# Modulated transformer block: rotary multi-head attention and top-two expert MLP

A Trainium2 kernel in raw Bass, and a series of changes to it. Each change is traced through the code, then its result is given.

`prepare` computes the modulation, normalises each batch, projects q, k and v, and splits q and k into three bf16 parts that sp stores to scratch tensors in DRAM. sp loads those parts back as operand rows, double-buffered by group parity, and `attend` runs a maximum pass and an exponential pass over 16 groups of four heads, while routing for the first batches starts beside its last steps. `mix` takes routed token rows from `slots` in tiles of 128, applies the expert MLP, writes `y_slots` and gathers two rows per token back. Each engine has its own program inside a block, and hand-counted semaphores order them: a `Count` gives the value to wait for and, through `back`, the amount by which a loop lowers the semaphore again on each trip.

## The inputs

The reference program's inputs, by name, type and shape:

~~~text
L0_attn_x: float32 [4, 1024, 128]
L0_attn_Wq: float32 [128, 128]
L0_attn_Wk: float32 [128, 128]
L0_attn_Wv: float32 [128, 128]
L0_attn_Wo: float32 [128, 128]
L0_ffn_rw1: float32 [128, 128]
L0_ffn_rb1: float32 [128]
L0_ffn_rw2: float32 [128, 8]
L0_ffn_rb2: float32 [8]
L0_ffn_we1: float32 [8, 128, 512]
L0_ffn_be1: float32 [8, 512]
L0_ffn_we2: float32 [8, 512, 128]
L0_ffn_be2: float32 [8, 128]
L0_c: float32 [4, 128]
L0_wmod: float32 [128, 768]
~~~

## The kernel

This version passes the check below. Parts that the changes do not touch are left out, as marked.

~~~python
from contextlib import ExitStack
import concourse.bass as bass
import concourse.mybir as mybir
import numpy as np
F32 = mybir.dt.float32
BF16 = mybir.dt.bfloat16
I32 = mybir.dt.int32
ALU = mybir.AluOpType
ACT = mybir.ActivationFunctionType
AX = mybir.AxisListType
P = 128
B, S, D = 4, 1024, 128
HEADS, HD = 16, 8
NE, HID = 8, 512
NT = S // P
GH = 4
GROUPS = HEADS // GH
NG = B * GROUPS
GF = GH * HD
EPS = 1e-5
BANK = 512
TERMS = ((0, 0), (0, 1), (1, 0), (1, 1), (0, 2), (2, 0))
HALF_ROWS = 3 * HD
MAX_ROW = HALF_ROWS
STEPS = 16
PAIR = 2 * STEPS
LEAD = 8
UNITS = GH * NT
RING = 4
HC = HID // P
QUAD = 4
TILES_B = -(-(2 * S // P + NE - 1) // QUAD) * QUAD
QUADS = TILES_B // QUAD
SLOTS_B = TILES_B * P
WRING = 4
QRING = 3
assert TILES_B % WRING == 0 and QUADS % QRING == 0
assert B == 4
class Count:
    def __init__(self):
        self.seen = 0
    def at(self, n):
        self.seen = max(self.seen, n)
        return n
    def more(self, n=1):
        return self.at(self.seen + n)
    def back(self, n=None):
        n = self.seen if n is None else n
        self.seen -= n
        return -n
def build(nc, t):
    with ExitStack() as ctx:
        def sb(name, shape, dt=F32):
            return ctx.enter_context(nc.sbuf_tensor(name, shape, dt))
        def scratch(name, shape, dt):
            return nc.dram_tensor(name, shape, dt, kind="Internal").ap()
        k = {
            "q_terms": scratch("q_terms", [NG, 2, len(TERMS) // 2, 2, HD, 2, S], BF16),
            "k_terms": scratch("k_terms", [NG, 2, len(TERMS) // 2, 2, HD, 2, S], BF16),
            "slots": scratch("slots", [B * SLOTS_B, D], F32),
            "y_slots": scratch("y_slots", [B * SLOTS_B, D], F32),
            "x": sb("x_sb", [P, B, NT, D]),
            "mod": sb("mod", [P, B, 6, D]),
            "ident": sb("ident", [P, P]),
            "ident16": sb("ident16", [P, P], BF16),
            "rsqrt_exp": sb("rsqrt_exp", [P, NT]),
            "wo": sb("wo", [P, D]), "rw1": sb("rw1", [P, D]), "rw2": sb("rw2", [P, NE]),
            "rb1": sb("rb1", [P, 1]), "rb2": sb("rb2", [P, NE]),
            "before": sb("before", [P, P]),
            "v": sb("v", [P, NG, NT, GF]),
            "ctx": sb("ctx", [P, NG, NT, GF]),
        }
        k["routing"] = routing(nc, ctx, k)
        with ExitStack() as operands:
            for name, blocks in (("q_max", 2), ("q_exp", 2), ("k_max", GH), ("k_exp", GH)):
                k[name] = [operands.enter_context(nc.sbuf_tensor(f"{name}{i}", [P, blocks, S], BF16))
                           for i in range(2)]
            k["v_grp"] = [operands.enter_context(nc.sbuf_tensor(f"v_grp{i}", [P, NT, GH, 32], F32))
                          for i in range(2)]
            for which in ("max", "exp"):
                k[f"in_{which}"] = [operands.enter_context(nc.semaphore(f"{which}_in{i}")) for i in range(2)]
            k["parts"] = [operands.enter_context(nc.sbuf_tensor(f"parts{i}", [P, 3, S], BF16)) for i in range(2)]
            for name in ("parts_ready", "parts_stored"):
                k[name] = operands.enter_context(nc.semaphore(name))
            prepare(nc, t, k)
            attend(nc, t, k)
        mix(nc, t, k)
LOADS = 8
def load_operands(sp, k, which, parity, group):
    q_of, k_of, loaded = (k[f"{name}_{which}"] for name in ("q", "k", "in"))
    for dst, src, blocks in ((q_of[parity], k["q_terms"], 1), (k_of[parity], k["k_terms"], 2)):
        for r in range(2):
            block = 2 * r * (blocks - 1)
            for half in range(2):
                row = 64 * r + 32 * half
                sp.dma_start(dst[row:row + HALF_ROWS, block:block + 2, :],
                             src[group, half, :, r].rearrange("t f u n -> t f (u n)")).then_inc(loaded[parity], 16)
def store_parts(sp, k, b):
    for qk, name in enumerate(("q_terms", "k_terms")):
        terms = k[name].rearrange("(b g) h t r f u n -> b h t g (r f u) n", b=B)
        sp.wait_ge(k["parts_ready"], qk + 1)
        for n, term in enumerate(TERMS):
            sp.dma_start(terms[b, n // 3, n % 3], k["parts"][qk][:, term[qk], :]).then_inc(k["parts_stored"], 16)
    sp.sem_inc(k["parts_ready"], -2)
def prepare(nc, t, k):
    with ExitStack() as ctx:
        def sb(name, shape, dt=F32):
            return ctx.enter_context(nc.sbuf_tensor(name, shape, dt))
        def sem(name):
            return ctx.enter_context(nc.semaphore(name))
        c_t = sb("c_t", [P, B])
        silu_c = sb("silu_c", [P, B])
        silu_cb = sb("silu_cb", [P, B, P])
        wmod = sb("wmod", [P, 6 * D])
        wq, wk, wv = sb("wq", [P, D]), sb("wk", [P, D]), sb("wv", [P, D])
        rope = sb("rope", [P, S])
        g_sign = sb("g_sign", [P, B * 2, D])
        g_size = sb("g_size", [P, B * 2, D])
        stats = sb("stats", [P, NT, 6])
        mean_var = sb("mean_var", [P, NT, 2])
        var_eps = sb("var_eps", [P, NT])
# ... lines 122 to 127 left out
        rest = [sb(f"rest{i}", [P, S]) for i in range(2)]
        parts, parts_stored = k["parts"], k["parts_stored"]
        CLEAR = 8
        CLEARS = B * SLOTS_B // (P * CLEAR)
        zero_rows = sb("zero_rows", [P, CLEAR * D])
        ps = [ctx.enter_context(nc.psum_tensor(f"prep{i}", [P, 2 * BANK], F32)) for i in range(4)]
# ... lines 134 to 138 left out
        zero_rows_ready = sem("zero_rows_ready")
        slots_cleared = sem("slots_cleared")
        later_consts_in = sem("later_consts_in")
        zeros_ready = sem("zeros_ready")
        silu_cb_ready = sem("silu_cb_ready")
        mod_ps_ready = sem("mod_ps_ready")
# ... lines 145 to 157 left out
        rot_ready = sem("rot_ready")
        part0_ready = sem("part0_ready")
        rest_ready = sem("rest_ready")
        part1_ready = sem("part1_ready")
        parts_ready = k["parts_ready"]
        block = ctx.enter_context(nc.Block())
        loads = [(c_t, t["c_t"]), (wmod, t["wmod"]), (wq, t["wq_t"]), (wk, t["wk_t"]), (wv, t["wv_t"]),
                 (rope, t["rope"])]
        later_loads = [(k["wo"], t["wo_t"]), (k["rw1"], t["rw1"]), (k["rw2"], t["rw2"]), (k["rb1"], t["rb1"]),
                       (k["rb2"], t["rb2"].to_broadcast([P, NE])), (k["before"], t["before"])]
        @block.sync
        def _(sp):
            for dst, src in loads:
                sp.dma_start(dst[:], src).then_inc(consts_in, 16)
            sp.dma_start(k["x"][:], t["x"].rearrange("b (t p) d -> p b t d", p=P)).then_inc(x_in, 16)
            for dst, src in later_loads:
                sp.dma_start(dst[:], src).then_inc(later_consts_in, 16)
            sp.wait_ge(zero_rows_ready, 1)
            for name in ("slots", "y_slots"):
                clear = k[name].rearrange("(n p r) d -> n p (r d)", p=P, r=CLEAR)
                for n in range(CLEARS):
                    sp.dma_start(clear[n], zero_rows[:]).then_inc(slots_cleared, 16)
            with sp.Fori(0, 2) as b:
                store_parts(sp, k, b)
            load_operands(sp, k, "max", 0, 0)
            sp.wait_ge(slots_cleared, 16 * 2 * CLEARS)
            with sp.Fori(2, B - 1) as b:
                store_parts(sp, k, b)
            sp.wait_ge(later_consts_in, 16 * len(later_loads))
        @block.gpsimd
        def _(pool):
            own = Count()
            pool.memset(zero_rows[:], 0.0).then_inc(zero_rows_ready, 1)
            pool.memset(k["rsqrt_exp"][:], -0.5).then_inc(pool_done, 1)
            pool.memset(k["ident"][:], 0.0).then_inc(pool_done, 1)
            pool.memset(k["ident16"][:], 0.0).then_inc(pool_done, 1)
            pool.wait_ge(pool_done, own.more(3))
            for m in ("ident", "ident16"):
                pool.affine_select(out=k[m][:], in_=k[m][:], compare_op=ALU.not_equal, fill=1.0, base=0,
                                   pattern=[[-1, P]], channel_multiplier=1).then_inc(ident_ready, 1)
            pool.sem_inc(pool_done, own.back())
            var, normed = Count(), Count()
            def norm_scale():
                pool.wait_ge(var_ready, var.more())
                pool.tensor_tensor(scale[:], var_eps[:], k["rsqrt_exp"][:], ALU.pow).then_inc(scale_ready, 1)
                pool.sem_inc(var_ready, var.back())
            pool.sem_inc(h_used, 1)
            def modulate(b):
                shape = [P, NT // 2, D]
                for half in range(2):
                    tiles = slice(half * NT // 2, (half + 1) * NT // 2)
                    pool.wait_ge(xn_ready, normed.more())
                    pool.tensor_tensor(xm[:, tiles], xn[:, tiles], k["mod"][:, b, 1, :].unsqueeze(1).to_broadcast(shape),
                                       ALU.mult).then_inc(pool_done, 1)
                    pool.wait_ge(pool_done, own.more())
                    if half == 0:
                        pool.wait_ge(h_used, 1)
                        pool.sem_inc(h_used, -1)
                    else:
                        pool.sem_inc(xn_used, 1)
                    pool.tensor_tensor(h[:, tiles], xm[:, tiles], k["mod"][:, b, 0, :].unsqueeze(1).to_broadcast(shape),
                                       ALU.add).then_inc(h_ready, 1)
                pool.sem_inc(xn_ready, normed.back(2))
                pool.sem_inc(pool_done, own.back(2))
            for i in range(2):
                for name in ("q_max", "q_exp", "k_max", "k_exp", "v_grp"):
                    pool.memset(k[name][i][:], 0.0).then_inc(zeros_ready, 1)
                if i == 0:
                    norm_scale()
            pool.wait_ge(mod_ready, 1)
            with pool.Fori(0, B - 1) as b:
                modulate(b)
                norm_scale()
            modulate(B - 1)
        @block.scalar
        def _(act):
            act.wait_ge(consts_in, 16 * len(loads))
            act.activation(silu_c[:], c_t[:], ACT.Silu).then_inc(silu_c_ready, 1)
            h_t_ps, v_ps = Count(), Count()
            rotated, rests, stored = Count(), Count(), Count()
            act.sem_inc(parts_stored, 16 * 2 * len(TERMS))
            with act.Fori(0, B) as b:
                for c in range(2):
                    act.wait_ge(h_t_ps_ready, h_t_ps.more())
                    act.copy(h_t[:, c * BANK:(c + 1) * BANK],
                             ps_t[:, c * BANK:(c + 1) * BANK]).then_inc(h_t_ready, 1)
                act.wait_ge(parts_stored, stored.more(16 * 2 * len(TERMS)))
                for qk in range(2):
                    act.wait_ge(rot_ready, rotated.more())
                    act.copy(parts[qk][:, 0, :], rot[qk][:]).then_inc(part0_ready, 1)
                for qk in range(2):
                    act.wait_ge(rest_ready, rests.more())
                    act.copy(parts[qk][:, 1, :], rest[qk][:]).then_inc(part1_ready, 1)
                act.wait_ge(v_ps_ready, v_ps.more())
                v_of = k["v"].rearrange("p (b g) t f -> p b g t f", b=B)
                act.copy(v_of[:, b], ps_v[:].rearrange("p (t g f) -> p g t f", t=NT, g=GROUPS))
                act.sem_inc(h_t_ps_ready, h_t_ps.back(2))
                act.sem_inc(parts_stored, stored.back(16 * 2 * len(TERMS)))
                act.sem_inc(rot_ready, rotated.back(2))
                act.sem_inc(rest_ready, rests.back(2))
                act.sem_inc(v_ps_ready, v_ps.back(1))
        @block.vector
        def _(dve):
            own, scaled = Count(), Count()
            def link(ins):
                ins.then_inc(dve_done, 1)
                dve.wait_ge(dve_done, own.more())
            def norm_variance(b):
                for i in range(NT):
                    dve.bn_stats(stats[:, i, :], k["x"][:, b, i, :]).then_inc(dve_done, 1)
                dve.wait_ge(dve_done, own.more(NT))
                for i in range(NT):
                    dve.bn_aggr(mean_var[:, i, :], stats[:, i, :]).then_inc(dve_done, 1)
                dve.wait_ge(dve_done, own.more(NT))
                dve.tensor_scalar(var_eps[:], mean_var[:, :, 1], EPS, None, ALU.add).then_inc(var_ready, 1)
            def norm_rows(b):
# ... lines 274 to 286 left out
            dve.wait_ge(silu_c_ready, 1)
            dve.tensor_copy(silu_cb[:], silu_c[:].unsqueeze(2).to_broadcast([P, B, P])).then_inc(silu_cb_ready, 1)
            norm_rows(0)
            mod = k["mod"][:].rearrange("p b s d -> p (b s d)")
# ... lines 291 to 305 left out
            dve.sem_inc(dve_done, own.back())
            dve.wait_ge(consts_in, 16 * len(loads))
            qk_ps = Count()
            part0, part1 = Count(), Count()
            def split(b, norm_next):
                if norm_next:
                    norm_variance(b + 1)
                    norm_rows(b + 1)
                for qk in range(2):
                    dve.wait_ge(qk_ps_ready, qk_ps.more())
                    dve.tensor_tensor(rot[qk][:], ps[1 + qk][:], rope[:], ALU.mult).then_inc(rot_ready, 1)
                for qk in range(2):
                    dve.wait_ge(part0_ready, part0.more())
                    dve.tensor_tensor(rest[qk][:], rot[qk][:], parts[qk][:, 0, :],
                                      ALU.subtract).then_inc(rest_ready, 1)
                for qk in range(2):
                    dve.wait_ge(part1_ready, part1.more())
                    dve.tensor_tensor(parts[qk][:, 2, :], rest[qk][:], parts[qk][:, 1, :],
                                      ALU.subtract).then_inc(parts_ready, 1)
                dve.sem_inc(qk_ps_ready, qk_ps.back())
                dve.sem_inc(part0_ready, part0.back())
                dve.sem_inc(part1_ready, part1.back())
            dve.wait_ge(zeros_ready, 10)
            for i in range(2):
                dve.memset(k["v_grp"][i][:, :, :, HD:HD + 1], 1.0)
                for r in range(2):
                    dve.memset(k["k_exp"][i][64 * r:64 * r + 32, 2 * r:2 * r + 2, :], 1.0)
            with dve.Fori(0, B - 1) as b:
                split(b, True)
            split(B - 1, False)
        @block.tensor
        def _(pe):
            pe.wait_ge(silu_cb_ready, 1)
            pe.wait_ge(consts_in, 16 * len(loads))
            for b in range(B):
                for half in range(2):
                    ins = pe.matmul(ps[b][:, half * BANK:half * BANK + 3 * D], silu_cb[:, b, :],
                                    wmod[:, half * 3 * D:(half + 1) * 3 * D], start=True, stop=True)
                ins.then_inc(mod_ps_ready, 1)
            pe.wait_ge(ident_ready, 2)
            pe.wait_ge(mod_ready, 1)
            h_in, h_t_in = Count(), Count()
            with pe.Fori(0, B):
                for i in range(NT):
                    if i % 4 == 0:
                        pe.wait_ge(h_ready, h_in.more())
                    ins = pe.transpose(ps_t[:, i * P:(i + 1) * P], h[:, i, :], k["ident"][:])
                    if i % 4 == 3:
                        ins.then_inc(h_t_ps_ready, 1)
                pe.wait_ge(h_t_ready, h_t_in.more(2))
                for w, out in ((wq, ps_q), (wk, ps_k)):
                    for c in range(2):
                        ins = pe.matmul(out[:, c * BANK:(c + 1) * BANK], w[:], h_t[:, c * BANK:(c + 1) * BANK],
                                        start=True, stop=True)
                        if w is wq and c == 0:
                            ins.then_inc(h_used, 1)
                    ins.then_inc(qk_ps_ready, 1)
                for i in range(NT):
                    ins = pe.matmul(ps_v[:, i * P:(i + 1) * P], h_t[:, i * P:(i + 1) * P], wv[:],
                                    start=True, stop=True)
                ins.then_inc(v_ps_ready, 1)
                pe.sem_inc(h_ready, h_in.back(2))
                pe.sem_inc(h_t_ready, h_t_in.back(2))
def attend(nc, t, k):
    with ExitStack() as ctx:
        def sb(name, shape, dt=F32):
            return ctx.enter_context(nc.sbuf_tensor(name, shape, dt))
        def psum(name, shape, dt=F32):
            return ctx.enter_context(nc.psum_tensor(name, shape, dt))
        def sem(name):
            return ctx.enter_context(nc.semaphore(name))
# ... lines 377 to 405 left out
        ctx_ready = sem("ctx_ready")
        spare = [part[:].rearrange("p a s -> p (a s)").bitcast(F32)[:, 0:S] for part in k["parts"]]
        r = route_buffers(k["routing"], sb, "_attend", spare[0], spare[1].rearrange("p (t d) -> p t d", d=D))
        banks, early_banks = ((ps[:, 0:BANK], ps[:, BANK:]) for ps in ps_max)
        MAX_DONE = (UNITS - LEAD) // 2
        NTABLES = 3 + 2 * NE + TILES_B + B
        block = ctx.enter_context(nc.Block())
        PAIRS = NG // 2
        FIRST = 2
# ... lines 415 to 417 left out
        def units(s):
            return (UNITS + LEAD + 2 * s, UNITS + LEAD + 2 * s + 1)
        def chain_step(s):
            after = s + LEAD // 2 + 1
            return after // STEPS if after % STEPS == 0 else None
        @block.sync
        def _(sp):
            def load(which, parity, group):
                load_operands(sp, k, which, parity, group)
            def negated_rows(parity):
                for head in range(GH):
                    row = 64 * (head % 2) + MAX_ROW
                    sp.dma_start(q_exp[parity][row:row + 3, head // 2, :],
                                 neg_rows[parity][head * 3 * NT:(head + 1) * 3 * NT, :]).then_inc(rows_in[parity], 16)
            rows, used = Count(), Count()
            load("max", 1, 1)
            for g in range(2):
                load("exp", g, g)
            store_parts(sp, k, B - 1)
            sp.wait_ge(neg_rows_ready, rows.more())
            negated_rows(0)
            load("max", 0, 2)
            sp.wait_ge(k["parts_stored"], 16 * 2 * len(TERMS))
            sp.sem_inc(neg_rows_ready, rows.back())
            with sp.Fori(0, PAIRS - 1) as p:
                sp.wait_ge(neg_rows_ready, rows.more())
                negated_rows(1)
                load("max", 1, 2 * p + 3)
                sp.wait_ge(exp_operands_used, used.more())
                load("exp", 0, 2 * p + 2)
                sp.wait_ge(neg_rows_ready, rows.more())
                negated_rows(0)
                load("max", 0, (2 * p + 4) % NG)
                sp.wait_ge(exp_operands_used, used.more())
                load("exp", 1, 2 * p + 3)
                sp.sem_inc(neg_rows_ready, rows.back(2))
                sp.sem_inc(exp_operands_used, used.back(2))
            sp.wait_ge(neg_rows_ready, rows.more())
            negated_rows(1)
        @block.gpsimd
        def _(pool):
            def fill(parity, group):
                pool.tensor_copy(v_grp[parity][:, :, :, 0:HD].rearrange("p t h f -> p (t h) f"),
                                 k["v"][:, group].rearrange("p t (h f) -> p (t h) f", h=GH)).then_inc(v_ready, 1)
            for g in range(2):
                fill(g, g)
            pool.memset(r.ones[:], 1.0).then_inc(r.tables_ready, 1)
            pool.memset(r.both[:], 0.0).then_inc(r.tables_ready, 1)
            pool.memset(r.lower[:], 0.0).then_inc(r.tables_ready, 1)
            pool.wait_ge(r.tables_ready, 3)
            for e in range(NE):
                pool.memset(r.order[:, e:e + 1], float(NE - e)).then_inc(r.tables_ready, 1)
                pool.memset(r.lower[:, e, 0:max(e, 1)], float(e > 0)).then_inc(r.tables_ready, 1)
            for n in range(TILES_B):
                pool.memset(r.tile_no[:, n, :], float(n)).then_inc(r.tables_ready, 1)
            for b in range(B):
                pool.memset(r.slot_base[:, b, :], float(b * SLOTS_B)).then_inc(r.tables_ready, 1)
            used = Count()
            with pool.Fori(0, PAIRS - 1) as p:
                for g in range(2):
                    pool.wait_ge(v_used, used.more())
                    fill(g, 2 * p + 2 + g)
                pool.sem_inc(v_used, used.back(2))
            route = route_on_pool(pool, k, r, banks)
            route.norm_scale()
            route.update(0, r.h)
            route.norm_scale()
            route.scatter_start(0)
            route.scatter(0)
            route.scatter(1)
        @block.tensor
        def _(pe):
            maxima_in = [Count(), Count()]
# ... lines 491 to 495 left out
            def max_scores(n):
                head, tile = unit(n)
                g = n // UNITS
                if n % UNITS == 0:
                    pe.wait_ge(max_in[g % 2], maxima_in[g % 2].at(16 * LOADS * (g // 2 + 1)))
                if n >= 2:
                    pe.wait_ge(max_taken, taken.at(n - 1))
# ... lines 503 to 509 left out
            def scores(s, place):
                head, g, c, tile = place, s // STEPS, s // NT % 2, s % NT
                if s % STEPS == 0 and place == 0:
                    pe.wait_ge(exp_in[g % 2], exps_in[g % 2].at(16 * LOADS * (g // 2 + 1)))
                    pe.wait_ge(rows_in[g % 2], rows[g % 2].at(16 * GH * (g // 2 + 1)))
                n = GH * s + place
# ... lines 516 to 521 left out
            def add_ctx(s, signal_v):
                g, tile = s // STEPS, s % NT
                pe.wait_ge(probs_ready, probs_in.at(GH * (s + 1)))
                if s % STEPS == 0:
                    pe.wait_ge(v_ready, v_in.at(g + 1))
                if tile == 0 and s:
                    pe.wait_ge(ctx_t_ready, evacuated.at(s // NT))
                for place in range(GH):
                    head = place
                    ins = pe.matmul(ps_ctx[32 * head:32 * head + 32, :], v_grp[g % 2][:, tile, head, :],
                                    probs[:, s % RING, head, :], start=tile == 0, stop=tile == NT - 1)
                    if place == 0 and s % STEPS == STEPS - 1:
                        ins.then_inc(exp_operands_used, 1)
                    if place == 0 and signal_v:
                        ins.then_inc(v_used, 1)
                ins.then_inc(ctx_added, 1)
# ... lines 538 to 549 left out
            def step(s, last=False, signal_v=False):
                more_scores = not (last and s == PAIR - 1)
                more_units = not (last and units(s)[0] >= 2 * UNITS)
                if more_scores:
                    scores(s + 1, 0)
                    scores(s + 1, 1)
                if (g := chain_step(s - 2)) is not None and not (last and g == 2):
                    pe.wait_ge(ctx_ready, normed.at((s - 1) // NT + 1))
                    turn_negated(g)
# ... lines 559 to 562 left out
                if more_units:
                    max_scores(units(s)[0])
                    max_scores(units(s)[1])
                if s % NT == 0 and s:
                    turn_ctx(s // NT - 1)
                if last and s >= MAX_DONE:
                    route_step(s - MAX_DONE)
            route = route_on_pe(pe, k, r, banks)
# ... lines 571 to 600 left out
            with pe.Fori(0, PAIRS - 1):
# ... lines 602 to 609 left out
                for i in range(2):
                    pe.sem_inc(max_in[i], maxima_in[i].back(16 * LOADS))
                    pe.sem_inc(exp_in[i], exps_in[i].back(16 * LOADS))
                    pe.sem_inc(rows_in[i], rows[i].back(16 * GH))
            for s in range(FIRST, PAIR):
                step(s, last=True)
            turn_ctx(3)
            pe.wait_ge(max_in[0], maxima_in[0].more(16 * LOADS))
        @block.scalar
        def _(act):
            scores_in, added, turned = Count(), Count(), Count()
            def exps(s, evacuate=None):
                for place in range(GH):
                    if place == 2 and evacuate is not None:
                        copy_ctx(evacuate)
                    n = GH * s + place
                    act.wait_ge(scores_ready, scores_in.at(n + 1))
                    if s >= RING and place == 0:
                        act.wait_ge(ctx_added, added.at(s - RING + 1))
                    act.activation(probs[:, s % RING, place, :], ps_scores[n % 2][:], ACT.Exp,
                                   scale=float(HD) ** -0.5).then_inc(probs_ready, 1)
            def copy_ctx(chunk):
                act.wait_ge(ctx_added, added.at(NT * (chunk + 1)))
                act.copy(ctx_t[chunk % 2][:], ps_ctx[:]).then_inc(ctx_t_ready, 1)
            def copy_negated(g):
                act.wait_ge(neg_turned, turned.at(g + 1))
                act.copy(neg_rows[g % 2][:], ps_turn[:].bitcast(BF16)[0:GH * 3 * NT, 0:P]).then_inc(neg_rows_ready, 1)
            def step(s, last=False):
                if (g := chain_step(s - 2)) is not None and not (last and g == 2):
                    copy_negated(g)
                chunk = s // NT if s % NT == NT - 1 else None
                if last and s == PAIR - 1:
                    copy_ctx(chunk)
                else:
                    exps(s + 1, chunk)
                if last and s >= MAX_DONE - 1:
                    route_step(s - MAX_DONE)
            route = route_on_act(act, k, r, banks)
            def route_step(n):
                if n == -1:
                    route.ctx(0)
                if n == 1:
                    route.copy(r.ctx_t)
                if n == 2:
                    route.ctx(1)
                if n == 5:
                    route.copy(r.ctx_t, early_banks)
                if n == 8:
                    route.copy(r.h_t)
                if n == 10:
                    route.silu()
                    route.finish()
            copy_negated(0)
            exps(0)
            for s in range(FIRST):
                step(s)
            with act.Fori(0, PAIRS - 1):
                for s in range(FIRST, FIRST + PAIR):
                    step(s)
                act.sem_inc(scores_ready, scores_in.back(GH * PAIR))
                act.sem_inc(ctx_added, added.back(PAIR))
                act.sem_inc(neg_turned, turned.back(2))
            for s in range(FIRST, PAIR):
                step(s, last=True)
        @block.vector
        def _(dve):
            scored, own = Count(), Count()
# ... lines 677 to 696 left out
            def norm_ctx(chunk, pair):
                dve.wait_ge(ctx_turned, turned.at(chunk + 1))
                view = ps_turn[:].rearrange("p (t c) -> p t c", c=32)
                dve.reciprocal(inv_sum[:], view[:, :, HD]).then_inc(sums_inverted, 1)
                dve.wait_ge(sums_inverted, inverted.more())
                out = k["ctx"][:, 2 * pair + chunk // 2].rearrange("p (c t) (h f) -> p c (t h) f", c=2, h=GH)
                dve.tensor_tensor(out[:, chunk % 2], view[:, :, 0:HD],
                                  inv_sum[:].unsqueeze(2).to_broadcast([P, 4 * GH, HD]),
                                  ALU.mult).then_inc(ctx_ready, 1)
            def step(s, pair, last=False):
                more_units = not (last and units(s)[0] >= 2 * UNITS)
                if more_units:
                    take_max(units(s)[0])
                    take_max(units(s)[1])
                if s % NT == 1 and s > NT:
                    norm_ctx(s // NT - 1, pair)
                if (g := chain_step(s)) is not None and not (last and g == 2):
                    split_negated(g)
                if last and s >= MAX_DONE:
                    route_step(s - MAX_DONE)
            route = route_on_dve(dve, k, r, banks)
            def route_step(n):
# ... lines 719 to 738 left out
                if n == 12:
                    route.first_choice()
                    route.second_choice()
                    route.slots(0)
                if n == 13:
                    route.norm(1, 0)
# ... lines 745 to 771 left out
def routing(nc, ctx, k):
    def sb(name, shape, dt=F32):
        return ctx.enter_context(nc.sbuf_tensor(name, shape, dt))
    def sem(name):
        return ctx.enter_context(nc.semaphore(name))
# ... lines 777 to 790 left out
    r.top = [sb(f"top{i}", [P, NT]) for i in range(2)]
    r.first = [sb(f"first{i}", [P, NT]) for i in range(2)]
    r.gap, r.tanh_gap = sb("gap", [P, NT]), sb("tanh_gap", [P, NT])
    r.weight = sb("weight", [P, B, 2, NT])
# ... lines 795 to 830 left out
def route_buffers(r, sb, suffix, ctx_t=None, gated=None):
    r.ctx_s = sb(f"ctx_s{suffix}", [P, NT, GROUPS, GF])
    r.ctx_t = sb(f"route_ctx_t{suffix}", [P, S]) if ctx_t is None else ctx_t
    r.gated = sb(f"gated{suffix}", [P, NT, D]) if gated is None else gated
    r.xn = sb(f"route_xn{suffix}", [P, NT, D])
# ... lines 836 to 868 left out
def route_on_act(act, k, r, banks):
    turns, routed, gaps = Count(), Count(), Count()
    ctx_of = k["ctx"].rearrange("p (b g) t f -> p b t g f", b=B)
    def ctx(b):
        act.copy(r.ctx_s[:], ctx_of[:, b]).then_inc(r.ctx_s_ready, 1)
    def copy(dst, banks=banks):
        for c in range(2):
            act.wait_ge(r.turned, turns.more())
            act.copy(dst[:, c * BANK:(c + 1) * BANK], banks[c]).then_inc(r.copied, 1)
    def silu():
        for c in range(2):
# ... lines 880 to 899 left out
def route_on_dve(dve, k, r, banks):
    wide = [P, NT, NE]
    own, scaled, attn, logits_in, count_in, tanhs, updated, ps_read = (Count() for _ in range(8))
    def mod(b, i):
        return k["mod"][:, b, i, :].unsqueeze(1).to_broadcast([P, NT, D])
    def over_e(v):
        return v[:].unsqueeze(2).to_broadcast(wide)
    def link(ins):
        ins.then_inc(r.dve_done, 1)
        dve.wait_ge(r.dve_done, own.more())
# ... lines 910 to 916 left out
    def residual(b):
        link(dve.tensor_tensor(k["x"][:, b], k["x"][:, b], r.gated[:], ALU.add))
# ... lines 919 to 934 left out
    def modulate(b):
        link(dve.tensor_tensor(r.xm[:], r.xn[:], mod(b, 4), ALU.mult))
# ... lines 937 to 955 left out
    def second_choice():
        top(1)
        dve.tensor_tensor(r.both[:, 0:NT, :], r.chosen[0][:], r.chosen[1][:], ALU.add).then_inc(r.both_ready, 1)
        dve.tensor_tensor(r.gap[:], r.top[0][:], r.top[1][:], ALU.subtract).then_inc(r.gap_ready, 1)
    def slots(b):
        dve.wait_ge(r.counts_ready, count_in.more())
        count = banks[1][:, 0:(NT + 1) * NE].rearrange("p (t e) -> p t e", e=NE)
# ... lines 963 to 1028 left out
def route_on_pe(pe, k, r, banks):
    staged, copies, h_in, acts, chosen_in, frees = (Count() for _ in range(6))
    def turn(to, src):
        for i in range(NT):
            at = i * P % BANK
# ... lines 1034 to 1096 left out
def mix(nc, t, k):
    with ExitStack() as ctx:
        def sb(name, shape, dt=F32):
            return ctx.enter_context(nc.sbuf_tensor(name, shape, dt))
        def psum(name, shape, dt=F32):
            return ctx.enter_context(nc.psum_tensor(name, shape, dt))
        def sem(name):
            return ctx.enter_context(nc.semaphore(name))
# ... lines 1105 to 1149 left out
        def _(sp):
            for dst, src in up_loads:
                sp.dma_start(dst, src).then_inc(up_weights_in, 16)
            used, ready = Count(), Count()
            stored = Count()
            quad_in = k["slots"].rearrange("(b q s p) d -> b q p s d", b=B, s=QUAD, p=P)
            quad_out = k["y_slots"].rearrange("(b q s p) d -> b q p s d", b=B, s=QUAD, p=P)
            out = t["out"].rearrange("b (t p) d -> b p t d", p=P)
            def load(b, q):
                sp.wait_ge(slots_used, used.more())
                sp.dma_start(slots_in[q % QRING][:], quad_in[b, q]).then_inc(slots_loaded[q % QRING], 16)
            def load_first(b):
                sp.wait_ge(r.scattered, 16 * 2 * NT * (b + 1))
                for q in range(QRING - 1):
                    load(b, q)
            def body(b, more, finished):
                for q in range(QUADS):
                    if q + QRING - 1 < QUADS:
                        load(b, q + QRING - 1)
                    if q == QUADS - 1 and more:
                        load_first(b + 1)
                    sp.wait_ge(y_ready, ready.more())
                    sp.dma_start(quad_out[b, q], y[:, QUAD * q:QUAD * (q + 1), :]).then_inc(y_stored, 16)
                    if q in finished:
                        store_out(finished[q])
                sp.wait_ge(y_stored, stored.more(16 * QUADS))
                sp.sem_inc(y_free, 1)
                sp.sem_inc(y_landed, 1)
                sp.sem_inc(slots_used, used.back(QUADS))
                sp.sem_inc(y_ready, ready.back())
                sp.sem_inc(y_stored, stored.back())
            def store_out(b):
                for half in range(2):
                    tiles = slice(half * NT // 2, (half + 1) * NT // 2)
                    sp.wait_ge(out_ready, 2 * b + half + 1)
                    sp.dma_start(out[b, :, tiles], k["x"][:, b, tiles]).then_inc(out_stored, 16)
            sp.sem_inc(slots_used, QRING)
            sp.sem_inc(y_free, 1)
            load_first(0)
            for dst, src in down_loads:
                sp.dma_start(dst, src).then_inc(down_weights_in, 16)
            with sp.Fori(0, B - 2) as b:
                body(b, True, {})
            body(B - 2, True, {QUADS - 1: 0})
            body(B - 1, False, {2: 1, QUADS - 1: 2})
            store_out(B - 1)
            sp.wait_ge(out_stored, 16 * 2 * B)
        @block.gpsimd
        def _(pool):
            route = route_on_pool(pool, k, r, banks)
            def scatter_and_route(b):
                route.scatter_start(b)
                route.scatter(0)
                route.scatter(1)
                route.norm_scale()
                route.update(b + 1, r.h)
            def combine_gather(b):
                pool.wait_ge(y_landed, b + 1)
                if b:
                    pool.wait_ge(rows_used, b)
                pool.tensor_copy(slot_back[:], r.slot[:, b]).then_inc(slot_back_ready, 1)
                pool.wait_ge(slot_back_ready, b + 1)
                for i in range(NT):
                    for n in range(2):
                        pool.indirect_dma_start(rows[n][:, i, :], None, k["y_slots"],
                                                bass.IndirectOffsetOnAxis(slot_back[:, n, i:i + 1], axis=0)
                                                ).then_inc(gathered[2 * i // NT], 16)
            route.update(1, r.xm)
            pool.wait_ge(h_moved, 1)
            with pool.Fori(0, B - 2) as b:
                scatter_and_route(b + 1)
            route.scatter_start(B - 1)
            route.scatter(0)
            route.scatter(1)
            for b in range(B):
                combine_gather(b)
        @block.scalar
        def _(act):
            slots, ups = Count(), Count()
            route = route_on_act(act, k, r, banks)
            def turned_rows(n):
                act.wait_ge(slots_turned, slots.more())
                act.copy(slots_t[n % 2][:], ps_t[n % 2][:, 0:P]).then_inc(slots_t_ready, 1)
            def hidden(n):
                act.wait_ge(up_ready, ups.more())
                for c in range(HC):
                    ins = act.activation(hid[n % 2][:, c, :], ps_up[n % 2][:, c * P:(c + 1) * P], ACT.Silu,
                                         bias=w_tile[n % WRING][:, W_B1 + c:W_B1 + c + 1])
                ins.then_inc(hid_ready, 1)
            def body(b, more, routed):
                if routed:
                    route.ctx(b + 2)
                for n in range(TILES_B):
                    if n + 2 < TILES_B or more:
                        turned_rows((n + 2) % TILES_B)
                    if n + 1 < TILES_B or more:
                        hidden((n + 1) % TILES_B)
                    if routed and n == 1:
                        route.copy(r.ctx_t)
                    if routed and n == 13:
                        route.copy(r.h_t)
                    if routed and n == 15:
                        route.silu()
                    if routed and n == 20:
                        route.tanh()
                act.sem_inc(slots_turned, slots.back(TILES_B if more else None))
                act.sem_inc(up_ready, ups.back(TILES_B if more else None))
                if routed:
                    route.finish()
            route.tanh()
            route.copy(r.h_t)
            route.silu()
            route.tanh()
            act.wait_ge(r.scattered, 16 * 2 * NT)
            act.copy(r.h[:], r.xm[:]).then_inc(h_moved, 1)
            route.finish()
            turned_rows(0)
            turned_rows(1)
            hidden(0)
            with act.Fori(0, B - 2) as b:
                body(b, True, True)
            body(B - 2, True, False)
            body(B - 1, False, False)
        @block.vector
        def _(dve):
# ... lines 1275 to 1277 left out
            def expert_of(b, n):
                return dve.value_load(r.expert[0:1, b, n:n + 1], min_val=0, max_val=NE - 1)
            def copy_w(n, e):
                dve.tensor_copy(w_tile[n % WRING][:], w_all[:, e, :]).then_inc(w_ready, 1)
# ... lines 1282 to 1356 left out
            route.second_choice()
            dve.wait_ge(up_weights_in, 16 * len(up_loads))
            for n in range(WRING - 1):
                copy_w(n, expert_of(0, n))
# ... lines 1361 to 1373 left out
        def _(pe):
# ... lines 1375 to 1377 left out
            def turn_slots(n):
                q = n // QUAD
                if n % QUAD == 0:
                    pe.wait_ge(slots_loaded[q % QRING], loaded[q % QRING].more(16))
                ins = pe.transpose(ps_t[n % 2][:, 0:P], slots_in[q % QRING][:, n % QUAD, :], k["ident"][:])
                ins.then_inc(slots_turned, 1)
            def up(n):
                pe.wait_ge(w_ready, ws.more())
                pe.wait_ge(slots_t_ready, slots.more())
                for c in range(HC):
                    ins = pe.matmul(ps_up[n % 2][:, c * P:(c + 1) * P], w_tile[n % WRING][:, c * P:(c + 1) * P],
# ... lines 1389 to 1436 left out
            up(0)
            pe.wait_ge(down_weights_in, 16 * len(down_loads))
            with pe.Fori(0, B - 2) as b:
                body(b, True, True)
# ... lines 1441 to 1457 left out
def kernel(**inputs):
# ... lines 1459 to 1472 left out
    t = {name: nc.dram_tensor(f"in_{name}", a.shape, F32, kind="ExternalInput").ap() for name, a in arrays.items()}
    t["out"] = nc.dram_tensor("out", (B, S, D), F32, kind="ExternalOutput").ap()
# ... lines 1475 to 1477 left out
~~~

## The check

Each version is built for the chip and then run in the instruction-level simulator with its race detector on. The run must end, and the outputs must be finite and agree with the reference within bounds. A version can fail by a data race (a PSUM bank conflict among them), a semaphore race, a deadlock, NaN or inf, wrong values, a read of memory that it has not written, or a refusal by the build. The simulator fills memory that was never written with NaN and refuses most reads of bytes that still belong to an earlier tile.

## Change 1, to the kernel above

~~~diff
--- before.py
+++ after.py
@@ -325,7 +325,7 @@
                 dve.sem_inc(qk_ps_ready, qk_ps.back())
                 dve.sem_inc(part0_ready, part0.back())
                 dve.sem_inc(part1_ready, part1.back())
-            dve.wait_ge(zeros_ready, 10)
+            dve.wait_ge(zeros_ready, 2)
             for i in range(2):
                 dve.memset(k["v_grp"][i][:, :, :, HD:HD + 1], 1.0)
                 for r in range(2):
~~~

The Vector engine's wait on zeros_ready in prepare now asks for 2 instead of 10. Two things are to be checked: whether the gpsimd memsets of v_grp and k_exp have all completed before the Vector engine writes its ones into those buffers, and whether the zeroing of q_max and k_max is ordered before the DMAs of load_operands write into them.

Ten gpsimd memsets each add 1 to `zeros_ready`, in the order q_max, q_exp, k_max, k_exp, v_grp for index 0, then for index 1. A count of 2 vouches for `q_max[0]` and `q_exp[0]`. Pass 0 is followed by `norm_scale()`, whose signal covers that pass but not pass 1. From the start of pass 1 to `pool.wait_ge(mod_ready, 1)`, gpsimd raises nothing but `zeros_ready`. `v_grp[1]` is the tenth memset, so with i = 1 `dve.memset(k["v_grp"][i][:, :, :, HD:HD + 1], 1.0)` writes column 8 unordered against the zeroing of the same bytes. `k_exp[1]`, the ninth, is exposed too, but dve writes it after `v_grp[1]`.

sp's first load follows `store_parts`, hence `parts_ready`, which dve raises after `qk_ps_ready`. PE gets there through `h_ready` from `modulate`, behind all ten memsets. By the Trainium skill's GPSIMD Engine Reference, a core finishes its share of one instruction before starting the next, and completion needs all eight cores. The q_max and k_max zeroing is therefore ordered. The race is on the ones, which late zeros can erase.

Verdict: it fails with a data race.

Result: the version failed with a data race.

~~~text
RaceCondition: Single-core race (core 0)
WRITE(v_grp1) without proper synchronization with prior op WRITE(v_grp1) which is Pool instruction #22, but this WRITE is only synchronized with Pool instructions through #17.
Prior Instruction I-195 :  PL Memset out=[dt.float32@v_grp1_set:[[1024, 128], [1, 1024]]] mode=Const constant=0  update:S[zeros_ready]++1
Current Instruction I-349 : DVE Memset out=[dt.float32@v_grp1_set+8:[[1024, 128], [32, 32]]] mode=Const constant=1065353216 
~~~

## Change 2, to the kernel above

~~~diff
--- before.py
+++ after.py
@@ -19,7 +19,8 @@
 GF = GH * HD
 EPS = 1e-5
 BANK = 512
-TERMS = ((0, 0), (0, 1), (1, 0), (1, 1), (0, 2), (2, 0))
+TERMS = ((0, 0), (0, 1), (0, 2), (1, 0), (1, 1), (2, 0))
+PARTS = 3
 HALF_ROWS = 3 * HD
 MAX_ROW = HALF_ROWS
 STEPS = 16
@@ -55,8 +56,8 @@
         def scratch(name, shape, dt):
             return nc.dram_tensor(name, shape, dt, kind="Internal").ap()
         k = {
-            "q_terms": scratch("q_terms", [NG, 2, len(TERMS) // 2, 2, HD, 2, S], BF16),
-            "k_terms": scratch("k_terms", [NG, 2, len(TERMS) // 2, 2, HD, 2, S], BF16),
+            "q_parts": scratch("q_parts", [PARTS, NG, 2, HD, 2, S], BF16),
+            "k_parts": scratch("k_parts", [PARTS, NG, 2, HD, 2, S], BF16),
             "slots": scratch("slots", [B * SLOTS_B, D], F32),
             "y_slots": scratch("y_slots", [B * SLOTS_B, D], F32),
             "x": sb("x_sb", [P, B, NT, D]),
@@ -85,22 +86,31 @@
             prepare(nc, t, k)
             attend(nc, t, k)
         mix(nc, t, k)
-LOADS = 8
+RUNS = {"q": ((0, 0, 0), (1, 1), (2,)), "k": ((0, 1, 2), (0, 1), (0,))}
+LOADS = 2 * sum(len(runs) for runs in RUNS.values())
 def load_operands(sp, k, which, parity, group):
-    q_of, k_of, loaded = (k[f"{name}_{which}"] for name in ("q", "k", "in"))
-    for dst, src, blocks in ((q_of[parity], k["q_terms"], 1), (k_of[parity], k["k_terms"], 2)):
+    loaded = k[f"in_{which}"][parity]
+    for name, runs in RUNS.items():
+        dst = k[f"{name}_{which}"][parity]
+        parts = k[f"{name}_parts"].rearrange("c g r f u n -> g r c f (u n)")[group]
         for r in range(2):
-            block = 2 * r * (blocks - 1)
-            for half in range(2):
-                row = 64 * r + 32 * half
-                sp.dma_start(dst[row:row + HALF_ROWS, block:block + 2, :],
-                             src[group, half, :, r].rearrange("t f u n -> t f (u n)")).then_inc(loaded[parity], 16)
+            block = 2 * r if name == "k" else 0
+            term = 0
+            for run in runs:
+                row = 64 * r + 32 * (term // 3) + HD * (term % 3)
+                first, n = run[0], len(run)
+                if n > 1 and run[0] == run[1]:
+                    src = parts[r, first:first + 1].to_broadcast([n, HD, 2 * S])
+                else:
+                    src = parts[r, first:first + n]
+                sp.dma_start(dst[row:row + HD * n, block:block + 2, :], src).then_inc(loaded, 16)
+                term += n
 def store_parts(sp, k, b):
-    for qk, name in enumerate(("q_terms", "k_terms")):
-        terms = k[name].rearrange("(b g) h t r f u n -> b h t g (r f u) n", b=B)
+    for qk, name in enumerate(("q_parts", "k_parts")):
+        parts = k[name].rearrange("c (b g) r f u n -> b c (g r f u) n", b=B)
         sp.wait_ge(k["parts_ready"], qk + 1)
-        for n, term in enumerate(TERMS):
-            sp.dma_start(terms[b, n // 3, n % 3], k["parts"][qk][:, term[qk], :]).then_inc(k["parts_stored"], 16)
+        for c in range(PARTS):
+            sp.dma_start(parts[b, c], k["parts"][qk][:, c, :]).then_inc(k["parts_stored"], 16)
     sp.sem_inc(k["parts_ready"], -2)
 def prepare(nc, t, k):
     with ExitStack() as ctx:
@@ -173,13 +183,15 @@
             for dst, src in later_loads:
                 sp.dma_start(dst[:], src).then_inc(later_consts_in, 16)
             sp.wait_ge(zero_rows_ready, 1)
-            for name in ("slots", "y_slots"):
+            def clear_rows(name):
                 clear = k[name].rearrange("(n p r) d -> n p (r d)", p=P, r=CLEAR)
                 for n in range(CLEARS):
                     sp.dma_start(clear[n], zero_rows[:]).then_inc(slots_cleared, 16)
+            clear_rows("slots")
             with sp.Fori(0, 2) as b:
                 store_parts(sp, k, b)
             load_operands(sp, k, "max", 0, 0)
+            clear_rows("y_slots")
             sp.wait_ge(slots_cleared, 16 * 2 * CLEARS)
             with sp.Fori(2, B - 1) as b:
                 store_parts(sp, k, b)
@@ -241,7 +253,7 @@
                     act.wait_ge(h_t_ps_ready, h_t_ps.more())
                     act.copy(h_t[:, c * BANK:(c + 1) * BANK],
                              ps_t[:, c * BANK:(c + 1) * BANK]).then_inc(h_t_ready, 1)
-                act.wait_ge(parts_stored, stored.more(16 * 2 * len(TERMS)))
+                act.wait_ge(parts_stored, stored.more(16 * 2 * PARTS))
                 for qk in range(2):
                     act.wait_ge(rot_ready, rotated.more())
                     act.copy(parts[qk][:, 0, :], rot[qk][:]).then_inc(part0_ready, 1)
@@ -252,7 +264,7 @@
                 v_of = k["v"].rearrange("p (b g) t f -> p b g t f", b=B)
                 act.copy(v_of[:, b], ps_v[:].rearrange("p (t g f) -> p g t f", t=NT, g=GROUPS))
                 act.sem_inc(h_t_ps_ready, h_t_ps.back(2))
-                act.sem_inc(parts_stored, stored.back(16 * 2 * len(TERMS)))
+                act.sem_inc(parts_stored, stored.back(16 * 2 * PARTS))
                 act.sem_inc(rot_ready, rotated.back(2))
                 act.sem_inc(rest_ready, rests.back(2))
                 act.sem_inc(v_ps_ready, v_ps.back(1))
@@ -437,7 +449,7 @@
             sp.wait_ge(neg_rows_ready, rows.more())
             negated_rows(0)
             load("max", 0, 2)
-            sp.wait_ge(k["parts_stored"], 16 * 2 * len(TERMS))
+            sp.wait_ge(k["parts_stored"], 16 * 2 * PARTS)
             sp.sem_inc(neg_rows_ready, rows.back())
             with sp.Fori(0, PAIRS - 1) as p:
                 sp.wait_ge(neg_rows_ready, rows.more())
~~~

The scratch tensors now hold each of three parts once, load_operands builds the term rows from RUNS, and the clearing of y_slots moves after the first load. Two things are to be checked: whether load_operands puts matching q and k parts in the same operand rows, and whether act's waits on parts_stored, with its initial credit, pass only after the previous batch's stores have landed.

`RUNS` gives q the parts 0,0,0,1,1,2 and k the parts 0,1,2,0,1,0, which pair up as the new `TERMS`. Runs have lengths 3, 2 and 1 on both sides, so both land at rows 64r, 64r + 32 and 64r + 48. Two names, two values of r and three runs make 12 loads, equal to `LOADS`. The rows match.

A batch now has 2 * 3 stores, 96 on `parts_stored`, and act's wait and decrement are both `16 * 2 * PARTS` = 96. The initial credit is still `16 * 2 * len(TERMS)` = 192. Trip 0 takes 96 and leaves 96. Trip 1's wait passes on that remainder with none of batch 0's six stores landed.

act's next gate is `rot_ready`, raised by dve, which waits for no store. `act.copy(parts[qk][:, 0, :], rot[qk][:])` with qk = 0 then overwrites part 0 while batch 0's first q store may still be reading it: a data race. The surplus would also satisfy attend's wait for 96 before batch 3's stores land, but trip 1 is met first.

Verdict: it fails with a data race.

Result: the version failed with a data race.

~~~text
RaceCondition: Single-core race (core 0)
WRITE(parts0) without proper synchronization with prior op READ(parts0) that updates parts_stored to 112, but this WRITE only waited on parts_stored >= 96 since its last clear or decrement (96 increments before that are not counted). The prior op is SDMA packets on HWDGE queue of SP (qSPDynamicHW) engines 0,1,2,3,4,5,6,7,8,9,10,11,12,13,14,15 (#25 on engine 0).
Prior Instruction I-88 :  SP DMACopy out=[dt.bfloat16@q_parts_set:R[SP_tmp_86][[1024, 128], [1, 1024]], R64[SP_bcreg1_lo:SP_bcreg1_hi]] in=[dt.bfloat16@parts0_set:[[3072, 128], [1, 1024]], R64[SP_bcreg1_lo:SP_bcreg1_hi]] queue=qSPDynamicHW mode=Copy oob_is_err=True cce_op=AluOpType.bypass single_packet=False ant_dge_precooked=True  update:S[parts_stored]+=16
[cut]
~~~

## Change 3, to the kernel above

~~~diff
--- before.py
+++ after.py
@@ -19,7 +19,8 @@
 GF = GH * HD
 EPS = 1e-5
 BANK = 512
-TERMS = ((0, 0), (0, 1), (1, 0), (1, 1), (0, 2), (2, 0))
+TERMS = ((0, 0), (0, 1), (0, 2), (1, 0), (1, 1), (2, 0))
+PARTS = 3
 HALF_ROWS = 3 * HD
 MAX_ROW = HALF_ROWS
 STEPS = 16
@@ -55,8 +56,8 @@
         def scratch(name, shape, dt):
             return nc.dram_tensor(name, shape, dt, kind="Internal").ap()
         k = {
-            "q_terms": scratch("q_terms", [NG, 2, len(TERMS) // 2, 2, HD, 2, S], BF16),
-            "k_terms": scratch("k_terms", [NG, 2, len(TERMS) // 2, 2, HD, 2, S], BF16),
+            "q_parts": scratch("q_parts", [PARTS, NG, 2, HD, 2, S], BF16),
+            "k_parts": scratch("k_parts", [PARTS, NG, 2, HD, 2, S], BF16),
             "slots": scratch("slots", [B * SLOTS_B, D], F32),
             "y_slots": scratch("y_slots", [B * SLOTS_B, D], F32),
             "x": sb("x_sb", [P, B, NT, D]),
@@ -85,22 +86,31 @@
             prepare(nc, t, k)
             attend(nc, t, k)
         mix(nc, t, k)
-LOADS = 8
+RUNS = {"q": ((0, 0, 0), (1, 1), (2,)), "k": ((0, 1, 2), (0, 1), (0,))}
+LOADS = 2 * sum(len(runs) for runs in RUNS.values())
 def load_operands(sp, k, which, parity, group):
-    q_of, k_of, loaded = (k[f"{name}_{which}"] for name in ("q", "k", "in"))
-    for dst, src, blocks in ((q_of[parity], k["q_terms"], 1), (k_of[parity], k["k_terms"], 2)):
+    loaded = k[f"in_{which}"][parity]
+    for name, runs in RUNS.items():
+        dst = k[f"{name}_{which}"][parity]
+        parts = k[f"{name}_parts"].rearrange("c g r f u n -> g r c f (u n)")[group]
         for r in range(2):
-            block = 2 * r * (blocks - 1)
-            for half in range(2):
-                row = 64 * r + 32 * half
-                sp.dma_start(dst[row:row + HALF_ROWS, block:block + 2, :],
-                             src[group, half, :, r].rearrange("t f u n -> t f (u n)")).then_inc(loaded[parity], 16)
+            block = 2 * r if name == "k" else 0
+            term = 0
+            for run in runs:
+                row = 64 * r + 32 * (term // 3) + HD * (term % 3)
+                first, n = run[0], len(run)
+                if n > 1 and run[0] == run[1]:
+                    src = parts[r, first:first + 1].to_broadcast([n, HD, 2 * S])
+                else:
+                    src = parts[r, first:first + n]
+                sp.dma_start(dst[row:row + HD * n, block:block + 2, :], src).then_inc(loaded, 16)
+                term += n
 def store_parts(sp, k, b):
-    for qk, name in enumerate(("q_terms", "k_terms")):
-        terms = k[name].rearrange("(b g) h t r f u n -> b h t g (r f u) n", b=B)
+    for qk, name in enumerate(("q_parts", "k_parts")):
+        parts = k[name].rearrange("c (b g) r f u n -> b c (g r f u) n", b=B)
         sp.wait_ge(k["parts_ready"], qk + 1)
-        for n, term in enumerate(TERMS):
-            sp.dma_start(terms[b, n // 3, n % 3], k["parts"][qk][:, term[qk], :]).then_inc(k["parts_stored"], 16)
+        for c in range(PARTS):
+            sp.dma_start(parts[b, c], k["parts"][qk][:, c, :]).then_inc(k["parts_stored"], 16)
     sp.sem_inc(k["parts_ready"], -2)
 def prepare(nc, t, k):
     with ExitStack() as ctx:
@@ -173,16 +183,18 @@
             for dst, src in later_loads:
                 sp.dma_start(dst[:], src).then_inc(later_consts_in, 16)
             sp.wait_ge(zero_rows_ready, 1)
-            for name in ("slots", "y_slots"):
+            def clear_rows(name):
                 clear = k[name].rearrange("(n p r) d -> n p (r d)", p=P, r=CLEAR)
                 for n in range(CLEARS):
                     sp.dma_start(clear[n], zero_rows[:]).then_inc(slots_cleared, 16)
+            clear_rows("slots")
             with sp.Fori(0, 2) as b:
                 store_parts(sp, k, b)
             load_operands(sp, k, "max", 0, 0)
-            sp.wait_ge(slots_cleared, 16 * 2 * CLEARS)
+            clear_rows("y_slots")
             with sp.Fori(2, B - 1) as b:
                 store_parts(sp, k, b)
+            sp.wait_ge(slots_cleared, 16 * 2 * CLEARS)
             sp.wait_ge(later_consts_in, 16 * len(later_loads))
         @block.gpsimd
         def _(pool):
@@ -235,13 +247,13 @@
             act.activation(silu_c[:], c_t[:], ACT.Silu).then_inc(silu_c_ready, 1)
             h_t_ps, v_ps = Count(), Count()
             rotated, rests, stored = Count(), Count(), Count()
-            act.sem_inc(parts_stored, 16 * 2 * len(TERMS))
+            act.sem_inc(parts_stored, 16 * 2 * PARTS)
             with act.Fori(0, B) as b:
                 for c in range(2):
                     act.wait_ge(h_t_ps_ready, h_t_ps.more())
                     act.copy(h_t[:, c * BANK:(c + 1) * BANK],
                              ps_t[:, c * BANK:(c + 1) * BANK]).then_inc(h_t_ready, 1)
-                act.wait_ge(parts_stored, stored.more(16 * 2 * len(TERMS)))
+                act.wait_ge(parts_stored, stored.more(16 * 2 * PARTS))
                 for qk in range(2):
                     act.wait_ge(rot_ready, rotated.more())
                     act.copy(parts[qk][:, 0, :], rot[qk][:]).then_inc(part0_ready, 1)
@@ -252,7 +264,7 @@
                 v_of = k["v"].rearrange("p (b g) t f -> p b g t f", b=B)
                 act.copy(v_of[:, b], ps_v[:].rearrange("p (t g f) -> p g t f", t=NT, g=GROUPS))
                 act.sem_inc(h_t_ps_ready, h_t_ps.back(2))
-                act.sem_inc(parts_stored, stored.back(16 * 2 * len(TERMS)))
+                act.sem_inc(parts_stored, stored.back(16 * 2 * PARTS))
                 act.sem_inc(rot_ready, rotated.back(2))
                 act.sem_inc(rest_ready, rests.back(2))
                 act.sem_inc(v_ps_ready, v_ps.back(1))
@@ -437,7 +449,7 @@
             sp.wait_ge(neg_rows_ready, rows.more())
             negated_rows(0)
             load("max", 0, 2)
-            sp.wait_ge(k["parts_stored"], 16 * 2 * len(TERMS))
+            sp.wait_ge(k["parts_stored"], 16 * 2 * PARTS)
             sp.sem_inc(neg_rows_ready, rows.back())
             with sp.Fori(0, PAIRS - 1) as p:
                 sp.wait_ge(neg_rows_ready, rows.more())
~~~

The scratch tensors now hold each part once, load_operands repeats parts through RUNS, parts_stored counts by PARTS, and the y_slots clear and the slots_cleared wait move later. Two things are to be checked: whether every clear has landed before zero_rows is released and the slots are used, and whether the parts load_operands reads have been stored and reach matching q and k rows.

`clear_rows` is called for `slots` before the first loop and for `y_slots` after the first load: 2 * 12 DMAs of 16, exactly 384. sp's wait for 384 now stands after `sp.Fori(2, B - 1)`, still inside prepare's block, while `zero_rows` lives until prepare's `ExitStack` closes. Scatter and the quad loads belong to later blocks. Every clear has landed by then, and no store of batches 0 to 2 stands behind the wait.

A batch's six stores add 96. act's credit is 96, trip 0 spends it, and trip 1's 96 can come only from batch 0, since batch 1's stores need trip 1's copies. `parts_ready` for batch 1 follows, then the load of group 0, so batch 0 is stored. Trips 2 and 3 wait in the same way for batches 1 and 2, still inside prepare's block. In attend the balance before batch 3 lands is 96 + 288 - 384 = 0, so sp's wait for 96 covers all six.

`RUNS` pairs q 0,0,0,1,1,2 with k 0,1,2,0,1,0, the six `TERMS`. Equal run lengths put both at rows 64r, 64r + 32 and 64r + 48, in 12 loads, which is `LOADS`.

Verdict: it passes the check.

Result: the version passed the check.
